# A change to a kernel

A Trainium2 kernel in Tile for eight cores. Each change is traced through the code before it is run; then its result is given, and at the end why.

## The inputs

From the reference program:

~~~python
kernel_name = 'mk_sandwich_d1_jaxref_r4_20619d'
~~~

The reference program's inputs, by name, type and shape, before any split over the cores:

~~~text
L0_attn_hidden_states: bfloat16 [2, 2048, 256]
L0_attn_wq: bfloat16 [256, 1024]
L0_attn_wk: bfloat16 [256, 1024]
L0_attn_wv: bfloat16 [256, 1024]
L0_attn_wo: bfloat16 [1024, 256]
L0_attn_rel_bias: bfloat16 [32, 16]
L0_ffn_gate_w: bfloat16 [8, 256]
L0_ffn_gate_b: bfloat16 [8]
L0_ffn_expert_w: bfloat16 [8, 256, 256]
L0_ffn_expert_b: bfloat16 [8, 256]
~~~

## The kernel

This version passes the check below. Lines that stand in the diff are not repeated here, as marked.

~~~python
import math
import numpy as np
from concourse import bass, mybir
from concourse.kernels.custom_comms.mesh import (
    tile_mesh_allgather_device,
    tile_mesh_alltoall_device,
)
from concourse.masks import make_identity
F32 = mybir.dt.float32
F16 = mybir.dt.float16
BF16 = mybir.dt.bfloat16
I32 = mybir.dt.int32
U32 = mybir.dt.uint32
ACT = mybir.ActivationFunctionType
ALU = mybir.AluOpType
GROUPS = [list(range(8))]
EPS = 1e-5
def input_shard_spec():
    return {}
def _bucket(rel):
    nb = 16
    out = np.where(rel > 0, nb, 0)
    rp = np.abs(rel)
    safe = np.maximum(rp, 1).astype(np.float32)
    large = 8 + (
        np.log(safe / np.float32(8)) / np.float32(math.log(16.0)) * np.float32(8)
    ).astype(np.int32)
    large = np.minimum(large, 15)
    return out + np.where(rp < 8, rp, large)
def _onehot():
    rel = 255 - np.arange(512)
    m = np.zeros((32, 513), np.float32)
    m[_bucket(rel), np.arange(512)] = 1.0
    m[31, 512] = 1.0
    m[15, :] -= 1.0
    return m
def kernel(tc, ins, outs):
    nc = tc.nc
    x = ins["L0_attn_hidden_states"]
    wq, wk, wv, wo = (ins["L0_attn_" + n] for n in ("wq", "wk", "wv", "wo"))
    relb = ins["L0_attn_rel_bias"]
    gate_w, gate_b = ins["L0_ffn_gate_w"], ins["L0_ffn_gate_b"]
    ew, eb = ins["L0_ffn_expert_w"], ins["L0_ffn_expert_b"]
    out = outs[0]
    x_flat = x.rearrange("b s d -> (b s) d")
    out_flat = out.rearrange("b s d -> (b s) d")
    onehot = nc.inline_tensor(_onehot(), name="onehot_c")
    scratch = nc.dram_tensor("bias_scratch", [2, 512], BF16)
    pid = nc.sync.partition_id()
# ... lines 50 to 141 stand in the diff
            nc.tensor.matmul(pb[0:2, :], rbf[:], oh[:, 0:512], start=True, stop=True)
# ... lines 143 to 239 stand in the diff
        recvs = [const.tile([128, 8, 128], BF16, name=f"recv{s}") for s in range(4)]
        def scores(b, qc, kp):
            s = ps_s.tile([128, 2, 512], F32, name="S")
            for j in range(2):
                kt = kp * 2 + j
                for h in range(2):
# ... lines 246 to 260 stand in the diff
                if blocks:
                    lo = j * 256 + (blocks[0] - 2 * qc) * 128
                    w = 128 * len(blocks)
                    c0 = (blocks[0] - kt) * 128 + 128
                    nc.vector.tensor_tensor(
# ... lines 266 to 273 stand in the diff
                    for qb in range(2):
                        V = VR if kt - (2 * qc + qb) >= 2 else VL
                        c = (h * 2 + qb) * 65
                        for half in range(2):
                            r = slice(half * 64, half * 64 + 64)
# ... lines 279 to 296 stand in the diff
            o = work.tile([128, 2, 2, 64], BF16, name="f_o")
            for qb in range(2):
                nc.vector.tensor_tensor(
                    o[:, qb],
                    sm[:, :, qb, 0:64],
# ... lines 302 to 307 stand in the diff
                nc.tensor.transpose(
                    pt[:, qb * 128 : (qb + 1) * 128],
                    o[:, qb].rearrange("p h d -> p (h d)"),
                    identb[:],
                )
            q8 = (qc % 4) * 2
# ... lines 314 to 371 stand in the diff
                nc.tensor.transpose(
# ... lines 373 to 487 stand in the diff
~~~

## The check

Each version is built for the chip and then run in the instruction-level simulator with its race detector on. The run must end, and the outputs must be finite and agree with the reference within bounds. A version can fail by a data race, a semaphore race, a deadlock, NaN or inf, wrong values, a read of memory that it has not written, or a refusal by the build. The simulator fills memory that was never written with NaN and refuses most reads of bytes that still belong to an earlier tile. Tile gives a tile its slot at its first write; tiles of one tag take their slots in the order in which the code first writes them, while other ready work may be reordered; a deadlock over slots is found when the kernel is built.

## Change 1, to the kernel above

~~~diff
--- before.py
+++ after.py
@@ -50,92 +50,110 @@
     from contextlib import ExitStack
     with ExitStack() as st:
         const = st.enter_context(tc.tile_pool(name="const", bufs=1))
-        work = st.enter_context(tc.tile_pool(name="work", bufs=3))
-        ptp = st.enter_context(tc.tile_pool(name="ptp", bufs=6))
-        ps_s = st.enter_context(
-            tc.tile_pool(name="ps_s", bufs=2, space=bass.MemoryType.PSUM)
+        work = st.enter_context(tc.tile_pool(name="work", bufs=2))
+        ptp = st.enter_context(tc.tile_pool(name="ptp", bufs=16))
+        PS = bass.MemoryType.PSUM
+        ps_s = st.enter_context(tc.tile_pool(name="ps_s", bufs=2, space=PS))
+        ps_acc = st.enter_context(tc.tile_pool(name="ps_acc", bufs=1, space=PS))
+        ps_m = st.enter_context(tc.tile_pool(name="ps_m", bufs=2, space=PS))
+        ET = mybir.EngineType
+        st.enter_context(
+            tc.manual_schedule(engines={ET.PE, ET.Activation, ET.DVE, ET.SP})
         )
-        ps_acc = st.enter_context(
-            tc.tile_pool(name="ps_acc", bufs=1, space=bass.MemoryType.PSUM)
-        )
-        ps_m = st.enter_context(
-            tc.tile_pool(name="ps_m", bufs=2, space=bass.MemoryType.PSUM)
-        )
-        xg = {}
-        for b in range(2):
-            for g in range(4):
-                xg[b, g] = const.tile([128, 4, 256], BF16, name=f"x_{b}_{g}")
-        def load_x(eng, b, g):
-            eng.dma_start(
-                out=xg[b, g][:],
-                in_=x[b, g * 512 : (g + 1) * 512, :].rearrange(
-                    "(t p) d -> p t d", p=128
-                ),
+        x_own = const.tile([128, 4, 256], BF16, name="x_own")
+        def load_own(s):
+            nc.sync.dma_start(
+                out=x_own[:, s, :], in_=x_flat[bass.ds(pid * 128 + s * 1024, 128), :]
             )
         w_s = {}
-        load_x(nc.scalar, 0, 0)
-        for n, w in (("k", wk), ("q", wq), ("v", wv)):
+        def load_w(n, w):
             t = const.tile([128, 2, 128], BF16, name="w_" + n)
             nc.sync.dma_start(
                 out=t[:],
                 in_=w[:, bass.ds(pid * 128, 128)].rearrange("(k p) f -> p k f", p=128),
             )
             w_s[n] = t
-        load_x(nc.scalar, 0, 1)
-        load_x(nc.sync, 0, 2)
-        load_x(nc.sync, 0, 3)
-        oh = const.tile([32, 513], F32, name="oh")
-        nc.gpsimd.dma_start(out=oh[:], in_=onehot[:, :])
+        load_own(0)
         rb = const.tile([32, 2], BF16, name="rb")
         nc.sync.dma_start(out=rb[:], in_=relb[:, bass.ds(pid * 2, 2)])
+        load_own(1)
+        load_w("k", wk)
+        load_w("q", wq)
+        load_w("v", wv)
+        load_own(2)
+        load_own(3)
+        oh = const.tile([32, 513], F32, name="oh")
+        nc.scalar.dma_start(out=oh[:], in_=onehot[:, :])
+        eps_t = const.tile([128, 1], F32, name="eps_t")
+        nc.vector.memset(eps_t[:], EPS)
         ident = const.tile([128, 128], F16, name="ident")
         make_identity(nc, ident[:])
+        jflip = const.tile([128, 128], BF16, name="jflip")
+        nc.gpsimd.memset(jflip[:], 0.0)
+        nc.gpsimd.affine_select(
+            out=jflip[:], in_=jflip[:], compare_op=ALU.not_equal, fill=1.0,
+            base=-127, pattern=[[1, 128]], channel_multiplier=1,
+        )
         identb = const.tile([128, 128], BF16, name="identb")
         nc.vector.tensor_copy(identb[:], ident[:])
-        for g in range(4):
-            load_x(nc.sync, 1, g)
+        identf = const.tile([128, 128], F32, name="identf")
+        nc.vector.tensor_copy(identf[:], ident[:])
+        ones_f = const.tile([128, 1], F32, name="ones_f")
+        nc.vector.memset(ones_f[:], 1.0)
+        eb_s = const.tile([128, 8 * 256], BF16, name="eb_s")
+        row0 = const.tile([128, 128], BF16, name="row0")
         wo_s = const.tile([128, 8, 256], BF16, name="wo_s")
-        nc.sync.dma_start(out=wo_s[:], in_=wo.rearrange("(r p) d -> p r d", p=128))
         ew_s = const.tile([128, 8, 2, 256], BF16, name="ew_s")
-        nc.sync.dma_start(
-            out=ew_s[:], in_=ew.rearrange("e (h p) d -> p e h d", p=128)
-        )
         gw_s = const.tile([8, 256], BF16, name="gw_s")
-        nc.sync.dma_start(out=gw_s[:], in_=gate_w[:, :])
         gb_s = const.tile([128, 8], BF16, name="gb_s")
-        nc.sync.dma_start(out=gb_s[:], in_=gate_b[None, :].to_broadcast([128, 8]))
-        eb_s = const.tile([128, 8 * 256], BF16, name="eb_s")
-        nc.gpsimd.memset(eb_s[:], 0.0)
-        nc.sync.dma_start(out=eb_s[0:1, :], in_=eb.rearrange("e o -> (e o)")[None, :])
-        row0 = const.tile([128, 128], BF16, name="row0")
-        nc.gpsimd.memset(row0[:], 0.0)
-        nc.gpsimd.memset(row0[0:1, :], 1.0)
-        x_own = const.tile([128, 4, 256], BF16, name="x_own")
-        for s in range(4):
+        def late_loads():
+            nc.sync.dma_start(out=wo_s[:], in_=wo.rearrange("(r p) d -> p r d", p=128))
             nc.sync.dma_start(
-                out=x_own[:, s, :], in_=x_flat[bass.ds(pid * 128 + s * 1024, 128), :]
-            )
-        def rsqrt(dst, var, n, tag):
-            v = work.tile([128, n], F32, name="rs_v" + tag)
-            h = work.tile([128, n], F32, name="rs_h" + tag)
-            t = work.tile([128, n], F32, name="rs_t" + tag)
+                out=ew_s[:], in_=ew.rearrange("e (h p) d -> p e h d", p=128)
+            )
+            nc.sync.dma_start(out=gw_s[:], in_=gate_w[:, :])
+            nc.sync.dma_start(out=gb_s[:], in_=gate_b[None, :].to_broadcast([128, 8]))
+            nc.gpsimd.memset(eb_s[:], 0.0)
+            nc.sync.dma_start(
+                out=eb_s[0:1, :], in_=eb.rearrange("e o -> (e o)")[None, :]
+            )
+            nc.gpsimd.memset(row0[:], 0.0)
+            nc.gpsimd.memset(row0[0:1, :], 1.0)
+        def rsqrt_act(dst, var):
+            sd = work.tile([128, 1], F32, name="rs_sd")
+            nc.scalar.activation(sd[:], var, ACT.Sqrt, bias=eps_t[:])
+            nc.vector.reciprocal(dst, sd[:])
+        def rsqrt_seed(dst, var):
+            v = work.tile([128, 1], F32, name="rs_v")
+            h = work.tile([128, 1], F32, name="rs_h")
             nc.vector.tensor_scalar(v[:], var, EPS, None, ALU.add)
+            nc.vector.tensor_scalar(
+                dst.bitcast(I32), v[:].bitcast(I32), -0.5, float(0x5F3759DF), ALU.mult, ALU.add
+            )
             nc.vector.tensor_scalar(h[:], v[:], -0.5, None, ALU.mult)
+            return h
+        def rsqrt_newton(dst, h):
+            t = work.tile([128, 1], F32, name="rs_t")
+            for _ in range(3):
+                nc.vector.scalar_tensor_tensor(
+                    t[:], dst, h[:, 0:1], dst, ALU.mult, ALU.mult
+                )
+                nc.vector.scalar_tensor_tensor(dst, t[:], 1.5, dst, ALU.add, ALU.mult)
+        def ln_stats(src, tag):
+            stt = work.tile([128, 6], F32, name="l_st" + tag)
+            mv = work.tile([128, 2], F32, name="l_mv" + tag)
+            rs = work.tile([128, 1], F32, name="l_rs" + tag)
+            nc.vector.bn_stats(stt[:], src)
+            nc.vector.bn_aggr(mv[:], stt[:])
+            return mv, rs
+        def ln_apply(dst, src, mv, rs):
             nc.vector.tensor_scalar(
-                t[:].bitcast(I32), v[:].bitcast(I32), 1, None, ALU.arith_shift_right
-            )
-            nc.vector.tensor_scalar(
-                dst.bitcast(I32), t[:].bitcast(I32), -1.0, float(0x5F3759DF), ALU.mult, ALU.add
-            )
-            for _ in range(3):
-                nc.vector.tensor_tensor(t[:], dst, dst, ALU.mult)
-                nc.vector.tensor_tensor(t[:], t[:], h[:], ALU.mult)
-                nc.vector.scalar_tensor_tensor(
-                    dst, t[:], 1.5, dst, ALU.add, ALU.mult
-                )
+                dst, src, mv[:, 0:1], rs[:], ALU.subtract, ALU.mult
+            )
         c_far = const.tile([128, 2], F32, name="c_far")
         et = const.tile([128, 2, 384], BF16, name="et")
-        def bias_table():
+        hk = const.tile([128, 2, 384], BF16, name="hk")
+        def bias_table_a():
             rbf = const.tile([32, 2], F32, name="rbf")
             nc.vector.tensor_copy(rbf[:], rb[:])
             pb = ps_m.tile([128, 512], F32, name="misc")
@@ -143,97 +161,88 @@
             eb2 = const.tile([2, 512], BF16, name="eb2")
             nc.scalar.activation(eb2[:], pb[0:2, :], ACT.Exp)
             nc.sync.dma_start(out=scratch[:, :], in_=eb2[:])
-            hk = const.tile([128, 2, 384], BF16, name="hk")
             for h in range(2):
                 base = scratch[h, 0:384]
                 ap = bass.AP(tensor=base.tensor, offset=base.offset, ap=[[1, 128], [1, 384]])
                 nc.sync.dma_start(out=hk[:, h, :], in_=ap)
+            rbr = const.tile([32, 2, 128], F32, name="rbr")
+            for h in range(2):
+                nc.vector.tensor_copy(
+                    rbr[:, h, :], rbf[:, h : h + 1].to_broadcast([32, 128])
+                )
             pc = ps_m.tile([128, 512], F32, name="misc")
-            rbr = const.tile([32, 2, 128], F32, name="rbr")
-            nc.vector.memset(rbr[:], 1.0)
-            nc.vector.tensor_scalar(rbr[:, 0, :], rbr[:, 0, :], rbf[:, 0:1], None, ALU.mult)
-            nc.vector.tensor_scalar(rbr[:, 1, :], rbr[:, 1, :], rbf[:, 1:2], None, ALU.mult)
             for h in range(2):
                 nc.tensor.matmul(
                     pc[:, h : h + 1], rbr[:, h, :], oh[:, 512:513], start=True, stop=True
                 )
             nc.scalar.activation(c_far[:], pc[:, 0:2], ACT.Exp)
+        def bias_table_b():
             for h in range(2):
                 pf = ps_m.tile([128, 512], F32, name="misc")
                 nc.tensor.matmul(pf[:, 0:384], jflip[:], hk[:, h, :], start=True, stop=True)
                 nc.vector.tensor_copy(et[:, h, :], pf[:, 0:384])
-        jflip = const.tile([128, 128], BF16, name="jflip")
-        nc.gpsimd.memset(jflip[:], 0.0)
-        nc.gpsimd.affine_select(
-            out=jflip[:],
-            in_=jflip[:],
-            compare_op=ALU.not_equal,
-            fill=1.0,
-            base=-127,
-            pattern=[[1, 128]],
-            channel_multiplier=1,
-        )
+        xs = [const.tile([128, 2, 128], F16, name=f"xs{s}") for s in range(4)]
+        xall = [const.tile([128, 8, 256], F16, name=f"xall{s}") for s in range(4)]
+        stats = {}
+        def tok_stats(s):
+            mv, rs = ln_stats(x_own[:, s, :], f"x{s}")
+            stats[s] = mv, rs
+        def tok_rs(s):
+            mv, rs = stats[s]
+            rsqrt_act(rs[:], mv[:, 1:2])
+        def tok_send(s):
+            mv, rs = stats[s]
+            xn = work.tile([128, 256], F16, name="p_xn")
+            ln_apply(xn[:], x_own[:, s, :], mv, rs)
+            pt = ps_m.tile([128, 2, 128], F16, name="misc")
+            for k in range(2):
+                nc.tensor.transpose(pt[:, k, :], xn[:, k * 128 : (k + 1) * 128], ident[:])
+            nc.vector.tensor_copy(xs[s][:], pt[:])
+            tile_mesh_allgather_device(
+                tc, xall[s][:], xs[s][:].rearrange("p k t -> p (k t)"),
+                "R P F -> S P R F", replica_groups=GROUPS,
+            )
         KT, QT, VL, VR = {}, {}, {}, {}
         for b in range(2):
-            for g in range(4):
-                KT[b, g] = const.tile([128, 512], F16, name=f"kt_{b}_{g}")
-                QT[b, g] = const.tile([128, 512], F16, name=f"qt_{b}_{g}")
-                VL[b, g] = const.tile([128, 4, 2, 65], BF16, name=f"vl_{b}_{g}")
-                VR[b, g] = const.tile([128, 4, 2, 65], BF16, name=f"vr_{b}_{g}")
-        def copy(eng, o, i):
+            KT[b] = const.tile([128, 2048], F16, name=f"kt_{b}")
+            QT[b] = const.tile([128, 2048], F16, name=f"qt_{b}")
+            VL[b] = const.tile([128, 16, 2, 65], BF16, name=f"vl_{b}")
+            VR[b] = const.tile([128, 16, 2, 65], BF16, name=f"vr_{b}")
+            nc.gpsimd.memset(VL[b][:, :, :, 64:65], 1.0)
+        def xslice(s, j):
+            return xall[s][:, 2 * j : 2 * j + 2, :].rearrange(
+                "p r (k t) -> p r k t", k=2
+            )
+        def proj(n, s, j, eng=None):
+            b, o = s // 2, (s % 2) * 1024 + j * 256
+            dst = (KT if n == "k" else QT)[b][:, o : o + 256]
+            pp = ps_m.tile([128, 256], F32, name="misc")
+            for k in range(2):
+                nc.tensor.matmul(
+                    pp[:], w_s[n][:, k, :], xslice(s, j)[:, :, k, :],
+                    start=k == 0, stop=k == 1,
+                )
             if eng is nc.scalar:
-                nc.scalar.copy(o, i)
+                nc.scalar.copy(dst, pp[:])
             else:
-                nc.vector.tensor_copy(o, i)
-        def prep(b, g, eng):
-            xt = xg[b, g]
-            stt = work.tile([128, 4, 6], F32, name="p_st")
-            mv = work.tile([128, 4, 2], F32, name="p_mv")
-            rs = work.tile([128, 4], F32, name="p_rs")
-            for t in range(4):
-                nc.vector.bn_stats(stt[:, t, :], xt[:, t, :])
-                nc.vector.bn_aggr(mv[:, t, :], stt[:, t, :])
-            rsqrt(rs[:], mv[:, :, 1], 4, "p")
-            xn = work.tile([128, 4, 256], F16, name="p_xn")
-            for t in range(4):
-                nc.vector.tensor_scalar(
-                    xn[:, t, :], xt[:, t, :], mv[:, t, 0:1], rs[:, t : t + 1],
-                    ALU.subtract, ALU.mult,
-                )
-            xT = work.tile([128, 2, 512], F16, name="p_xT", bufs=2)
-            for k in range(2):
-                pt = ps_m.tile([128, 512], F16, name="misc")
-                for t in range(4):
-                    nc.tensor.transpose(
-                        pt[:, t * 128 : (t + 1) * 128],
-                        xn[:, t, k * 128 : (k + 1) * 128],
-                        ident[:],
-                    )
-                copy(eng, xT[:, k, :], pt[:])
-            for n, dst in (("k", KT[b, g]), ("q", QT[b, g])):
-                pp = ps_m.tile([128, 512], F32, name="misc")
+                nc.vector.tensor_copy(dst, pp[:])
+        def proj_v(s, j):
+            b, t0 = s // 2, (s % 2) * 8 + j * 2
+            pv = ps_m.tile([128, 2, 128], F32, name="misc")
+            for t in range(2):
                 for k in range(2):
                     nc.tensor.matmul(
-                        pp[:], w_s[n][:, k, :], xT[:, k, :], start=k == 0, stop=k == 1
+                        pv[:, t, :], xslice(s, j)[:, t, k, :], w_s["v"][:, k, :],
+                        start=k == 0, stop=k == 1,
                     )
-                copy(eng, dst[:], pp[:])
-            pv = ps_m.tile([128, 512], F32, name="misc")
-            for t in range(4):
-                for k in range(2):
-                    nc.tensor.matmul(
-                        pv[:, t * 128 : (t + 1) * 128],
-                        xT[:, k, t * 128 : (t + 1) * 128],
-                        w_s["v"][:, k, :],
-                        start=k == 0,
-                        stop=k == 1,
-                    )
-            pv4 = pv[:].rearrange("p (t h d) -> p t h d", t=4, h=2)
-            nc.vector.memset(VL[b, g][:, :, :, 64:65], 1.0)
-            nc.vector.tensor_copy(VL[b, g][:, :, :, 0:64], pv4)
+            nc.vector.tensor_copy(
+                VL[b][:, t0 : t0 + 2, :, 0:64],
+                pv[:].rearrange("p t (h d) -> p t h d", h=2),
+            )
             for h in range(2):
                 nc.gpsimd.tensor_scalar(
-                    VR[b, g][:, :, h, :], VL[b, g][:, :, h, :], c_far[:, h : h + 1], 0.0,
-                    ALU.mult, ALU.add,
+                    VR[b][:, t0 : t0 + 2, h, :], VL[b][:, t0 : t0 + 2, h, :],
+                    c_far[:, h : h + 1], 0.0, ALU.mult, ALU.add,
                 )
         rall = const.tile([128, 64], F32, name="rall")
         sends = [const.tile([128, 8, 128], BF16, name=f"send{s}") for s in range(4)]
@@ -246,15 +255,16 @@
                     r = slice(h * 64, h * 64 + 64)
                     nc.tensor.matmul(
                         s[:, h, j * 256 : (j + 1) * 256],
-                        KT[b, kt // 4][r, (kt % 4) * 128 : (kt % 4 + 1) * 128],
-                        QT[b, qc // 2][r, (qc % 2) * 256 : (qc % 2 + 1) * 256],
-                        start=True,
-                        stop=True,
+                        KT[b][r, kt * 128 : (kt + 1) * 128],
+                        QT[b][r, qc * 256 : (qc + 1) * 256],
+                        start=True, stop=True,
                     )
             return s
-        def expo(s, qc, kp):
+        def expo(s):
             p = ptp.tile([128, 2, 512], BF16, name="P")
             nc.scalar.activation(p[:], s[:], ACT.Exp)
+            return p
+        def band(qc, kp, p):
             for j in range(2):
                 kt = kp * 2 + j
                 blocks = [q for q in (2 * qc, 2 * qc + 1) if abs(q - kt) <= 1]
@@ -266,8 +276,7 @@
                         p[:, :, lo : lo + w], p[:, :, lo : lo + w], et[:, :, c0 : c0 + w],
                         ALU.mult,
                     )
-            return p
-        def av(b, qc, kp, p, accs):
+        def av(b, qc, kp, p, accs, first, last):
             for j in range(2):
                 kt = kp * 2 + j
                 for h in range(2):
@@ -279,18 +288,19 @@
                             nc.tensor.matmul(
                                 accs[half][:, c : c + 65],
                                 p[r, h, j * 256 + qb * 128 : j * 256 + (qb + 1) * 128],
-                                V[b, kt // 4][r, kt % 4, h, :],
-                                start=kp == 0 and j == 0 and h == 0 and qb == 0,
-                                stop=kp == 7 and j == 1,
+                                V[b][r, kt, h, :],
+                                start=first and j == 0 and h == 0 and qb == 0,
+                                stop=last and j == 1,
                                 skip_group_check=True,
                             )
-        def finish_chunk(b, qc, accs):
+        def finish(b, qc, accs):
             tmp = work.tile([128, 260], F32, name="f_tmp")
             nc.vector.tensor_copy(tmp[:], accs[0][:, 0:260])
             sm = work.tile([128, 2, 2, 65], F32, name="f_sum")
             nc.vector.tensor_tensor(
                 sm[:].rearrange("p h q d -> p (h q d)"), tmp[:], accs[1][:, 0:260], ALU.add
             )
+            yield
             i = (b * 8 + qc) * 4
             r = rall[:, i : i + 4]
             nc.vector.reciprocal(r, sm[:, :, :, 64].rearrange("p h q -> p (h q)"))
@@ -302,6 +312,7 @@
                     r.rearrange("p (h q) -> p h q", h=2)[:, :, qb][:, :, None].to_broadcast([128, 2, 64]),
                     ALU.mult,
                 )
+            yield
             s = b * 2 + qc // 4
             pt = ps_m.tile([128, 256], BF16, name="misc")
             for qb in range(2):
@@ -314,58 +325,75 @@
             nc.vector.tensor_copy(
                 sends[s][:, q8 : q8 + 2, :].rearrange("p r t -> p (r t)"), pt[:]
             )
+            if qc % 4 == 3:
+                tile_mesh_alltoall_device(
+                    tc, recvs[s][:], sends[s][:], replica_groups=GROUPS
+                )
         x1 = const.tile([128, 4, 256], F32, name="x1")
         x2T = const.tile([128, 4, 2, 128], BF16, name="x2T")
-        psums = [const.tile([128, 2, 2], F32, name=f"psums{b}") for b in range(2)]
+        psums = const.tile([128, 4, 2], F32, name="psums")
         pall = [const.tile([128, 8, 2], F32, name=f"pall{b}") for b in range(2)]
         pmine = [const.tile([128, 2], F32, name=f"pmine{b}") for b in range(2)]
-        def layer_norm_stats(src, tag):
-            stt = work.tile([128, 6], F32, name="l_st" + tag)
-            mv = work.tile([128, 2], F32, name="l_mv" + tag)
-            rs = work.tile([128, 1], F32, name="l_rs" + tag)
-            nc.vector.bn_stats(stt[:], src)
-            nc.vector.bn_aggr(mv[:], stt[:])
-            rsqrt(rs[:], mv[:, 1:2], 1, "l")
-            return mv, rs
-        def post(s):
+        def post(s, tail):
             b = s // 2
             po = ps_m.tile([128, 256], F32, name="misc")
             for r in range(8):
                 nc.tensor.matmul(
                     po[:], recvs[s][:, r, :], wo_s[:, r, :], start=r == 0, stop=r == 7
                 )
-            mv, rs = layer_norm_stats(po[:], "a")
+                if r % 2 == 1:
+                    yield
             y = work.tile([128, 256], F32, name="po_y")
-            nc.vector.tensor_scalar(
-                y[:], po[:], mv[:, 0:1], rs[:], ALU.subtract, ALU.mult
-            )
+            def rsq(mv, rs):
+                if tail:
+                    rsqrt_act(rs[:], mv[:, 1:2])
+                    return
+                h = rsqrt_seed(rs[:], mv[:, 1:2])
+                yield
+                rsqrt_newton(rs[:], h)
+                yield
+            mv, rs = ln_stats(po[:], "a")
+            yield
+            yield from rsq(mv, rs)
+            ln_apply(y[:], po[:], mv, rs)
             nc.vector.tensor_tensor(x1[:, s, :], y[:], x_own[:, s, :], ALU.add)
-            mv, rs = layer_norm_stats(x1[:, s, :], "b")
+            yield
+            mv, rs = ln_stats(x1[:, s, :], "b")
+            yield
+            yield from rsq(mv, rs)
             xn = work.tile([128, 256], F32, name="po_xn")
-            nc.vector.tensor_scalar(
-                xn[:], x1[:, s, :], mv[:, 0:1], rs[:], ALU.subtract, ALU.mult
-            )
+            ln_apply(xn[:], x1[:, s, :], mv, rs)
+            yield
+            pq = ps_m.tile([128, 2], F32, name="misc")
+            for k in range(2):
+                nc.tensor.matmul(
+                    pq[:, k : k + 1], xn[:, k * 128 : (k + 1) * 128], ones_f[:],
+                    start=True, stop=True,
+                )
+            if s % 2 == 0:
+                nc.vector.tensor_copy(psums[:, s, :], pq[:])
+            else:
+                nc.vector.tensor_tensor(pmine[b][:], pq[:], psums[:, s - 1, :], ALU.add)
+                tile_mesh_allgather_device(
+                    tc, pall[b][:], pmine[b][:], "R P F -> S P R F", replica_groups=GROUPS
+                )
+            yield
             pt = ps_m.tile([128, 2, 128], F32, name="misc")
             for k in range(2):
                 nc.tensor.transpose(pt[:, k, :], xn[:, k * 128 : (k + 1) * 128], identf[:])
-            nc.vector.tensor_reduce(
-                psums[b][:, s % 2, :], pt[:], mybir.AxisListType.X, ALU.add
-            )
             nc.vector.tensor_copy(x2T[:, s, :, :], pt[:])
-        identf = const.tile([128, 128], F32, name="identf")
-        nc.vector.tensor_copy(identf[:], ident[:])
         ewT = const.tile([128, 2, 8 * 256], BF16, name="ewT")
         gwT = const.tile([128, 2, 8], F32, name="gwT")
         def expert_prep(e):
+            pt = ps_m.tile([128, 2, 256], BF16, name="misc")
             for k in range(2):
-                pt = ps_m.tile([128, 256], BF16, name="misc")
                 for h in range(2):
                     nc.tensor.transpose(
-                        pt[:, h * 128 : (h + 1) * 128],
+                        pt[:, k, h * 128 : (h + 1) * 128],
                         ew_s[:, e, h, k * 128 : (k + 1) * 128],
                         identb[:],
                     )
-                nc.vector.tensor_copy(ewT[:, k, e * 256 : (e + 1) * 256], pt[:])
+            nc.vector.tensor_copy(ewT[:, :, e * 256 : (e + 1) * 256], pt[:])
         def gate_prep():
             pt = ps_m.tile([128, 2, 8], BF16, name="misc")
             for k in range(2):
@@ -373,115 +401,225 @@
                     pt[:, k, :], gw_s[:, k * 128 : (k + 1) * 128], identb[0:8, 0:8]
                 )
             nc.vector.tensor_scalar(gwT[:], pt[:], 1.0 / 2048, None, ALU.mult)
-        gates = {}
+        gates, dgap = {}, {}
         def gating(b):
-            nc.vector.tensor_tensor(
-                pmine[b][:], psums[b][:, 0, :], psums[b][:, 1, :], ALU.add
-            )
-            tile_mesh_allgather_device(
-                tc, pall[b][:], pmine[b][:], "R P F -> S P R F", replica_groups=GROUPS
-            )
             ps = work.tile([128, 2], F32, name="g_ps")
             nc.vector.tensor_reduce(
                 ps[:], pall[b][:].rearrange("p r k -> p k r"), mybir.AxisListType.X, ALU.add
             )
+            yield
             pl = ps_m.tile([128, 8], F32, name="misc")
             for k in range(2):
                 nc.tensor.matmul(
                     pl[:], ps[:, k : k + 1].to_broadcast([128, 128]), gwT[:, k, :],
                     start=k == 0, stop=k == 1,
                 )
+            yield
             lg = work.tile([128, 8], F32, name="g_lg")
             nc.vector.tensor_tensor(lg[:], pl[:], gb_s[:], ALU.add)
             top = const.tile([128, 8], F32, name=f"g_top{b}")
             idx = const.tile([128, 8], U32, name=f"g_idx{b}")
             nc.vector.max(top[:], lg[:])
             nc.vector.max_index(idx[:], top[:], lg[:])
-            d = work.tile([128, 1], F32, name="g_d")
+            d = const.tile([128, 1], F32, name=f"g_d{b}")
             nc.vector.tensor_tensor(d[:], top[:, 0:1], top[:, 1:2], ALU.subtract)
+            dgap[b] = d, idx
+        def gate_values(b):
+            d, idx = dgap[b]
             th = work.tile([128, 1], F32, name="g_th")
             nc.scalar.activation(th[:], d[:], ACT.Tanh, scale=0.5)
             g = const.tile([128, 2], F32, name=f"g_{b}")
             nc.vector.tensor_scalar(g[:, 0:1], th[:], 0.5, 0.5, ALU.mult, ALU.add)
             nc.vector.tensor_scalar(g[:, 1:2], th[:], -0.5, 0.5, ALU.mult, ALU.add)
-            gates[b] = (g, idx)
-        fin = [const.tile([128, 2, 256], BF16, name=f"fin{b}") for b in range(2)]
-        fall = [const.tile([128, 8, 512], BF16, name=f"fall{b}") for b in range(2)]
-        def ffn(b):
-            g, idx = gates[b]
-            es = [
+            gates[b] = g
+        fin = [const.tile([128, 256], BF16, name=f"fin{s}") for s in range(4)]
+        fall = [const.tile([128, 8, 256], BF16, name=f"fall{s}") for s in range(4)]
+        experts = {}
+        def ffn_experts(b):
+            idx = dgap[b][1]
+            experts[b] = [
                 nc.tensor.value_load(idx[0:1, i : i + 1], min_val=0, max_val=7)
                 for i in range(2)
             ]
-            for i in range(2):
-                s = b * 2 + i
-                ph = ps_m.tile([128, 2, 256], F32, name="misc")
-                for j in range(2):
-                    sl = bass.ds(es[j] * 256, 256)
-                    for k in range(2):
-                        nc.tensor.matmul(
-                            ph[:, j, :], x2T[:, s, k, :], ewT[:, k, sl],
-                            start=k == 0, stop=False,
-                        )
+        ges = {}
+        def ffn_mm(s):
+            ph = ps_s.tile([128, 2, 256], F32, name="S")
+            for j in range(2):
+                sl = bass.ds(experts[s // 2][j] * 256, 256)
+                for k in range(2):
                     nc.tensor.matmul(
-                        ph[:, j, :], row0[:], eb_s[:, sl], start=False, stop=True
+                        ph[:, j, :], x2T[:, s, k, :], ewT[:, k, sl], start=k == 0, stop=False
                     )
-                ge = work.tile([128, 2, 256], F32, name="ge")
-                nc.scalar.activation(ge[:], ph[:], ACT.Gelu)
-                y0 = work.tile([128, 256], F32, name="y0")
-                nc.vector.tensor_scalar(y0[:], ge[:, 0, :], g[:, 0:1], None, ALU.mult)
-                nc.vector.scalar_tensor_tensor(
-                    y0[:], ge[:, 1, :], g[:, 1:2], y0[:], ALU.mult, ALU.add
-                )
-                mv, rs = layer_norm_stats(y0[:], "c")
-                nc.vector.tensor_scalar(
-                    y0[:], y0[:], mv[:, 0:1], rs[:], ALU.subtract, ALU.mult
-                )
-                nc.vector.tensor_tensor(fin[b][:, i, :], y0[:], x1[:, s, :], ALU.add)
+                nc.tensor.matmul(ph[:, j, :], row0[:], eb_s[:, sl], start=False, stop=True)
+            ge = work.tile([128, 2, 256], F32, name="ge")
+            nc.scalar.activation(ge[:], ph[:], ACT.Gelu)
+            ges[s] = ge
+        ys = {}
+        def ffn_mix(s):
+            g, ge = gates[s // 2], ges[s]
+            y0 = work.tile([128, 256], F32, name="y0")
+            nc.vector.tensor_scalar(y0[:], ge[:, 0, :], g[:, 0:1], None, ALU.mult)
+            nc.vector.scalar_tensor_tensor(
+                y0[:], ge[:, 1, :], g[:, 1:2], y0[:], ALU.mult, ALU.add
+            )
+            mv, rs = ln_stats(y0[:], "c")
+            rsqrt_act(rs[:], mv[:, 1:2])
+            ys[s] = y0, mv, rs
+        def ffn_out(s):
+            y0, mv, rs = ys[s]
+            ln_apply(y0[:], y0[:], mv, rs)
+            nc.vector.tensor_tensor(fin[s][:], y0[:], x1[:, s, :], ALU.add)
+        def ffn_gather(s):
             tile_mesh_allgather_device(
-                tc,
-                fall[b][:],
-                fin[b][:].rearrange("p i d -> p (i d)"),
-                "R P F -> S P R F",
-                replica_groups=GROUPS,
-            )
-            for i in range(2):
-                s = b * 2 + i
-                nc.sync.dma_start(
-                    out=out_flat[s * 1024 : (s + 1) * 1024, :].rearrange(
-                        "(r p) d -> p r d", p=128
-                    ),
-                    in_=fall[b][:, :, i * 256 : (i + 1) * 256],
-                )
-        bias_table()
-        for g in range(4):
-            prep(0, g, nc.scalar)
-        gate_prep()
-        background = [lambda g=g: prep(1, g, nc.vector) for g in range(4)]
-        background += [lambda e=e: expert_prep(e) for e in range(8)]
-        steps = [(s // 2, (s % 2) * 4 + q, kp) for s in range(4) for q in range(4) for kp in range(8)]
+                tc, fall[s][:], fin[s][:], "R P F -> S P R F", replica_groups=GROUPS
+            )
+            nc.sync.dma_start(
+                out=out_flat[s * 1024 : (s + 1) * 1024, :].rearrange(
+                    "(r p) d -> p r d", p=128
+                ),
+                in_=fall[s][:],
+            )
+        dummy = const.tile([128, 1], F32, name="dummy")
+        def preload(func):
+            nc.scalar.activation(dummy[:], ones_f[:], func)
+        tok_stats(0)
+        tok_rs(0)
+        tok_send(0)
+        tok_stats(1)
+        tok_rs(1)
+        tok_send(1)
+        tok_stats(2)
+        tok_stats(3)
+        tok_rs(2)
+        tok_rs(3)
+        bias_table_a()
+        tok_send(2)
+        tok_send(3)
+        late_loads()
+        pieces = {
+            -1: [("k", 0, 0, nc.scalar), ("q", 0, 0)],
+            0: [("k", 0, 1)], 1: [("k", 0, 2)], 2: [("k", 0, 3)], 3: [("q", 0, 1)],
+            7: [("k", 1, 0)], 8: [("k", 1, 1)], 9: [("k", 1, 2)], 10: [("k", 1, 3)],
+            14: [("q", 0, 2)], 20: [("q", 0, 3)],
+            26: [("q", 1, 0)], 28: [("q", 1, 1)], 30: [("q", 1, 2)], 31: [("q", 1, 3)],
+        }
+        after = {
+            3: [bias_table_b],
+            4: [lambda: proj_v(0, 0)], 5: [lambda: proj_v(0, 1)],
+            6: [lambda: proj_v(0, 2)], 7: [lambda: proj_v(0, 3)],
+            11: [lambda: proj_v(1, 0)], 12: [lambda: proj_v(1, 1)],
+            13: [lambda: proj_v(1, 2)], 14: [lambda: proj_v(1, 3)],
+        }
+        fill = [gate_prep]
+        for s in (2, 3):
+            for j in range(4):
+                fill.append(lambda s=s, j=j: proj("k", s, j))
+        fill.append(lambda: proj("q", 2, 0))
+        for s in (2, 3):
+            for j in range(4):
+                fill.append(lambda s=s, j=j: proj_v(s, j))
+        for s in (2, 3):
+            for j in range(4):
+                if (s, j) != (2, 0):
+                    fill.append(lambda s=s, j=j: proj("q", s, j))
+        fill += [lambda e=e: expert_prep(e) for e in range(8)]
+        order = [(0, q, k) for h in range(2) for q in range(2) for k in range(4 * h, 4 * h + 4)]
+        order += [(0, q, k) for q in range(2, 8) for k in range(8)]
+        order += [(1, q, k) for q in range(8) for k in range(8)]
+        av_order = [(b, q, k) for b in range(2) for q in range(8) for k in range(8)]
+        where = {o: i for i, o in enumerate(order)}
+        LAG = 2
+        P = {}
+        bg = []
+        na = 0
         accs = None
-        n = 0
-        for b, qc, kp in steps:
+        def chunk_done(b, qc, accs):
+            yield from finish(b, qc, accs)
+            if qc % 4 == 3:
+                s = b * 2 + qc // 4
+                if s == 3:
+                    return
+                for _ in range(5):
+                    yield
+                yield from post(s, False)
+                if s == 1:
+                    for _ in range(5):
+                        yield
+                    yield from gating(0)
+                    yield
+                    gate_values(0)
+        def do_av():
+            nonlocal na, accs
+            b, qc, kp = av_order[na]
             if kp == 0:
                 accs = [ps_acc.tile([128, 512], F32, name=f"acc{i}") for i in range(2)]
-            s = scores(b, qc, kp)
-            p = expo(s, qc, kp)
-            av(b, qc, kp, p, accs)
-            n += 1
-            if n % 4 == 0 and background and n >= 8:
-                background.pop(0)()
+            av(b, qc, kp, P.pop((b, qc, kp)), accs, kp == 0, kp == 7)
+            na += 1
             if kp == 7:
-                finish_chunk(b, qc, accs)
-                if qc % 4 == 3:
-                    sc = b * 2 + qc // 4
-                    tile_mesh_alltoall_device(
-                        tc, recvs[sc][:], sends[sc][:], replica_groups=GROUPS
-                    )
-                    post(sc)
-                    if sc == 1:
-                        gating(0)
-                    if sc == 3:
-                        ffn(0)
-                        gating(1)
-                        ffn(1)
+                g = chunk_done(b, qc, accs)
+                next(g, None)
+                return g
+            return None
+        N = len(order)
+        for a in pieces[-1]:
+            proj(*a)
+        S = {0: scores(*order[0])}
+        for i in range(N):
+            for a in pieces.get(i, ()):
+                proj(*a)
+            if i + 1 < N:
+                S[i + 1] = scores(*order[i + 1])
+            new = []
+            if i >= 5:
+                for _ in range(2):
+                    if na < N and where[av_order[na]] <= i - LAG:
+                        g = do_av()
+                        if g:
+                            new.append(g)
+                            break
+            b, qc, kp = order[i]
+            P[order[i]] = p = expo(S.pop(i))
+            band(qc, kp, p)
+            for f in after.get(i, ()):
+                f()
+            busy = len(bg)
+            bg = [g for g in bg if next(g, StopIteration) is not StopIteration]
+            bg += new
+            if i >= 16 and fill and (busy < 2):
+                fill.pop(0)()
+        preload(ACT.Gelu)
+        while na < N:
+            g = do_av()
+        for f in fill:
+            f()
+        for _ in bg:
+            for _ in _:
+                pass
+        for _ in g:
+            pass
+        ffn_experts(0)
+        ffn_mm(0)
+        ffn_mm(1)
+        preload(ACT.Sqrt)
+        ffn_mix(0)
+        for _ in post(3, True):
+            pass
+        preload(ACT.Gelu)
+        ffn_out(0)
+        for _ in gating(1):
+            pass
+        gate_values(1)
+        ffn_experts(1)
+        ffn_mm(2)
+        ffn_mm(3)
+        preload(ACT.Sqrt)
+        ffn_mix(1)
+        ffn_out(1)
+        ffn_gather(0)
+        ffn_gather(1)
+        ffn_mix(2)
+        ffn_out(2)
+        ffn_gather(2)
+        ffn_mix(3)
+        ffn_out(3)
+        ffn_gather(3)
~~~

### Trace

1. Hunks, in diff order.
- Pools: `work` bufs 3→2, `ptp` 6→16, plus `tc.manual_schedule` for PE, Activation, DVE, SP. The `xg` tiles are gone and `x_own` loads move first.
- Setup: `eps_t`, `jflip`, `identf`, `ones_f` are made early; wo/ew/gate/eb loads move to `late_loads`.
- rsqrt is split into `rsqrt_act` and `rsqrt_seed`/`rsqrt_newton`; `ln_stats`/`ln_apply` are new.
- `bias_table` is split into a and b, with the `hk` tile hoisted above them.
- Own tokens are normalised, transposed and all-gathered into `xall[s]`. `KT/QT/VL/VR` become one tile per batch, filled by `proj` and `proj_v`.
- `expo`/`band` are split. `av` takes `first`/`last`. `finish`, `post`, `gating` become generators.
- FFN is split into mm, mix, out, gather. A driver uses `order`, `av_order`, `LAG`, `pieces`, `after`, `fill`.

2. PSUM size. `S` is [128,2,512] F32, 4 KiB, 2 banks, times 2 bufs = 4 banks. `acc0`, `acc1` take 2 and `misc` takes 2. The total of 8 fits. The printed SBUF growth (`ptp` 10 × 2 KiB, `xall` 4 × 4 KiB, `fall` 4 × 4 KiB) is partly offset by dropping `xg` (16 KiB), and the total likely stays below 208 KiB; no byte sum is made here.

3. rsqrt. Does dropping the shift break the seed? `v[:].bitcast(I32), -0.5, float(0x5F3759DF), ALU.mult, ALU.add` computes magic − bits/2 in fp32, rounded to a few hundred units; that is a seed-level error. Newton does t = y·h·y with h = −v/2, then (t+1.5)·y, three times. The values converge, and all operands are in SBUF.

4. Is `proj` ready for each `scores`? `pieces[-1]` writes K tokens 0–255 and Q tokens 0–255, which serve `order[0]` = (0,0,0). i=0 writes K 256–511 before S[1] = (0,0,1). i=2 writes k(0,3) before S[3]. i=3 writes q(0,1) before S[4] = (0,1,0). i=7 writes k(1,0), kt 8 and 9, before S[8] = (0,0,4). i=10 writes k(1,3) before S[11]. i=14 writes q(0,2) before S[16]. i=20, 26, 28, 30, 31 precede orders 24, 32, 40, 48, 56. Within an iteration, `for a in pieces.get(i, ())` stands above `scores(*order[i + 1])`, so K and Q close.

5. S slots. At iteration i, S[i+1] needs the slot of S[i−1], whose reader `expo` was traced in iteration i−1. That cannot jam.

6. V readiness, run by hand. `order` opens with h=0, q=0, k=0..3, so `where[(0,0,0)]`=0, `where[(0,0,1)]`=1, `where[(0,0,2)]`=2, `where[(0,0,3)]`=3. The body of iteration i runs pieces, scores, then `if i >= 5:` with up to two `do_av`, then `expo`, `band`, and only then `for f in after.get(i, ()): f()`.
- i=4: no av; `after[4]` is `[lambda: proj_v(0, 0)]`, with t0 = 0, which writes kt 0 and 1.
- i=5: na=0, where 0 ≤ 3, so av kp=0 reads kt 0 and 1, both written. `do_av` returns None, so there is no break. na=1, where 1 ≤ 3, so av(0,0,1) is traced and reads kt 2 and 3.
- Only afterwards does `after[5]` trace `proj_v(0, 1)`, with t0 = 2, which writes kt 2 and 3.

7. Does anything else write those bytes first? `nc.gpsimd.memset(VL[b][:, :, :, 64:65], 1.0)` fills only column 64. Columns 0:64 of `VL` come only from `proj_v`, and all of `VR` comes only from the `nc.gpsimd.tensor_scalar` in `proj_v`. `pieces` holds only "k" and "q". The `proj_v` entries in `fill` are for s=2,3, which is batch 1, and start after i=16. Nothing covers batch 0, kt 2.

8. Which bytes does the read touch? For qc=0, kp=1, j=0, kt=2, qb=0: kt − 0 = 2 ≥ 2 selects VR, so the moving operand is `VR[0][r, 2, h, :]`, wholly unwritten. For qb=1: 2 − 1 = 1 selects VL, with columns 0:64 of kt 2 unwritten.

9. Could scheduling put `proj_v(0,1)` before the read? PE and DVE are in the `manual_schedule` set. Dependencies are also derived from traced accesses in code order: a read traced before a write is ordered before it (write after read). The projection copy is thus held behind the matmul. No schedule repairs it.

10. At i=6, na=2 reads kt 4 and 5 before `after[6]` writes them, and na=3 (where 3 ≤ 4) reads kt 6 and 7, which `after[7]` writes. The second half is sound: kp=4 is read at i=10 (where 8), yet `proj_v(1,0)` is in `after[11]`, so kt 8 and 9 are unwritten at i=10. This line corrects itself: the second half fails too. kp=5 is read at i=11 and written in `after[12]`.

11. Is an earlier build failure forced by slots? `P` has at most about 6 live tiles out of 16. Accumulators are released by the first step of `finish`, which `next(g, None)` runs before the next kp=0. `misc`: `po` in `post` is held across yields and `pl` in `gating` across one, but `gating(0)` follows `post(1)` in one generator and posts start 32 steps apart. One slot always stays free for the brief users.

12. `ge` has 2 slots. `ffn_mm(3)` writes the fourth tile before `ffn_mix(1)` reads the second. ACT would wait on DVE. The two DVE multiplies of `ffn_mix(1)` that read `ge[1]` need `g_0` and `ge[1]`, neither made by a later ACT instruction, and the DVE work before them does not need `ge[3]`. With order kept per engine this resolves. A builder that keeps one global order would jam here, and the printed lines do not say which.

13. Tail. After i=127, na = 126. The `while` traces kp 6 and 7, so `g` is the last chunk's generator and is drained before `post(3, True)`. Its `finish` sends the fourth all-to-all. This closes.

14. Weighing. The reads at i=5 of `VR[0]` at kt 2 and 3, and of columns 0:64 of `VL[0]` at kt 2, come before any write, on every schedule, and the simulator refuses or sees NaN fill there. Met first is a read of never-written memory, ahead of any NaN in an output. The `ge` slot order is a lesser possibility of deadlock at build. The forecast is an unwritten-memory read in the second `av`.

Verdict before the run: it reads memory that it has not written, or goes out of bounds (chance of passing: 4 in 100).

### Result

The version read memory that it had not written, or went out of bounds.

~~~text
concourse.bass_interp.WorkerFailure: Worker process crashed during simulation: 1 (exit code 1), 2 (exit code 1), 3 (exit code 1), 4 (exit code 1), 6 (exit code 1), 7 (exit code 1), 8 (exit code 1)
Worker 1 raised RuntimeError: Attempt to read data for sbuf tensor et_156 (id: 25) accessed memory that's uninitialized
(The other workers' errors are in this exception's `raised`, and on stderr.)
~~~

## Trying a fix

Worker 1 read `et_156` unwritten. Only `bias_table_b` writes `et`, from `after[3]`, yet `band` runs from i=0. There qc=0, kp=0 gives blocks [0, 1], so its multiply reads `et`; the change's `band(qc, kp, p)` above the `after` loop sets this off. The early multiplies must be traced after `bias_table_b` and before their first `av` at i=5. Holding them keeps the delayed table, where moving the table forward would not. The same slip, found in steps 6 and 10, remains for V: kp 0 and 1 are read at i=5, kp 2 and 3 at i=6, kp 4 to 7 at i=10 to 13. Each `proj_v` must stand in an earlier `after` entry; moving only those entries keeps the order of `av`.

~~~diff
--- before.py
+++ after.py
@@ -506,8 +506,8 @@
         after = {
             3: [bias_table_b],
-            4: [lambda: proj_v(0, 0)], 5: [lambda: proj_v(0, 1)],
-            6: [lambda: proj_v(0, 2)], 7: [lambda: proj_v(0, 3)],
-            11: [lambda: proj_v(1, 0)], 12: [lambda: proj_v(1, 1)],
-            13: [lambda: proj_v(1, 2)], 14: [lambda: proj_v(1, 3)],
+            4: [lambda: proj_v(0, 0), lambda: proj_v(0, 1)],
+            5: [lambda: proj_v(0, 2), lambda: proj_v(0, 3)],
+            9: [lambda: proj_v(1, 0)], 10: [lambda: proj_v(1, 1)],
+            11: [lambda: proj_v(1, 2)], 12: [lambda: proj_v(1, 3)],
         }
         fill = [gate_prep]
@@ -532,4 +532,5 @@
         P = {}
         bg = []
+        held = []
         na = 0
         accs = None
@@ -580,7 +581,9 @@
             b, qc, kp = order[i]
             P[order[i]] = p = expo(S.pop(i))
-            band(qc, kp, p)
+            held.append((qc, kp, p))
             for f in after.get(i, ()):
                 f()
+            while i >= 3 and held:
+                band(*held.pop(0))
             busy = len(bg)
             bg = [g for g in bg if next(g, StopIteration) is not StopIteration]
~~~

The first four bands now follow the write of `et`, and every V pair is written at least one iteration before its `av`. No tile is added; at most four P tiles wait in `held`, within the 16 slots. The moved `misc` users stay brief. What may remain is a fault that the first one hid, such as a race in a collective. Passing is more likely than not. Chance of passing: 72 in 100.

The patched version passed the check.

The run confirms that the repairs of `et` and V together suffice for the check; neither repair ran alone, and no chip ran it. The patch cures both faults. It gives up the places of seven `proj_v` calls and puts the bands of i=4 and 5 behind them. "Each `proj_v` must stand in an earlier `after` entry" is false: `proj_v(0, 0)` rightly stays in entry 4.

## Why change 1 failed

Tile derives dependencies from the accesses in the order in which the code traces them, so a write traced later can only be held behind the earlier read. Before the change, `bias_table()` and the four `prep(0, g, nc.scalar)` calls stood above the loop, so `et` and batch 0's V were traced first.

A chip would be harmed (not run): the same instruction order would multiply `P` by leftover SBUF bytes.

The trace in hindsight. The outcome was reached by a wrong first cause. Step 6 listed `band` before the `after` loop but never asked who writes `et`. Step 14 is right that a read of never-written memory is met first, but false in placing it "in the second `av`"; the read of `et` at i=0 comes five iterations earlier. Step 2 wrongly counts `fall` as growth: it was 2 × 8 KiB before and is 4 × 4 KiB after, which does not affect the outcome.

The V fault of steps 6 to 10 recounts correctly, but the first run stopped before showing it. The patched version lacks it: kp=1 is still read at i=5, now after its write in `after[4]`, and kp=4 at i=10, after `after[9]`.

Step 12 left the `ge` order to unseen builder behaviour; those lines stand unchanged in the patched version, which built and ran to the end.

To carry over. When a change turns a table or projection into a deferred call inside a software-pipelined loop, list every reader of its output, the mask or bias multiply as well as the matmul, and for each slice that is read compare the iteration and the position within the body of its first read and of the write that fills it.
